# Expert stage: weight loads cut into pieces, and the order of token gathers and output adds on the Pool queue

A Trainium2 kernel in raw Bass, reviewed for correctness before it was run.

## The reference

~~~python
import numpy as np
import jax
import jax.numpy as jnp
def _softmax(x, axis=-1):
    return jax.nn.softmax(x, axis=axis)
def _gelu(x):
    return jax.nn.gelu(x, approximate=True)
def _silu(x):
    return jax.nn.silu(x)
def _sigmoid(x):
    return jax.nn.sigmoid(x)
def _layernorm(x, axis=-1, eps=1e-05):
    m = jnp.mean(x, axis=axis, keepdims=True)
    v = jnp.var(x, axis=axis, keepdims=True)
    return (x - m) / jnp.sqrt(v + eps)
def _scatter_add(tgt, idx, src, axis=0):
    return tgt.at[idx].add(src)
def _segment_sum(src, seg, n):
    return jax.ops.segment_sum(src, seg, n)
kernel_name = 'mk_flamingo_gated_d1_seqx_r4_29505f'
def setup_inputs(seed: int=0):
    np.random.seed(seed)
    _w = jnp.asarray
    def _rec_inputs():
        import jax
        import jax.numpy as jnp
        _rk = jax.random.key(seed)
        x = 7.22e-05 + 1 * jax.random.normal(jax.random.fold_in(_rk, 1), (8, 256, 512), jnp.float32)
        _lenS = 256 - jax.random.randint(jax.random.fold_in(_rk, 7), (8,), 0, max(1, 256 // 4) + 1, jnp.int32)
        _lenS2 = 256 - jax.random.randint(jax.random.fold_in(_rk, 8), (8,), 0, max(1, 256 // 4) + 1, jnp.int32)
        _ctx_2048P = jax.random.normal(jax.random.fold_in(_rk, 11), (8, 16, 512), jnp.float32)
        _ctx_2048c = jax.random.dirichlet(jax.random.fold_in(_rk, 511), 0.3 * jnp.ones((16,), jnp.float32), (8, 256))
        _ctx_2048t = jnp.einsum('bsk,bkd->bsd', _ctx_2048c, _ctx_2048P)
        _ctx_2048t = _ctx_2048t * jax.lax.rsqrt(jnp.mean(jnp.square(_ctx_2048t)) + 1e-12) * 0.953939
        ctx_2048 = 4.13588e-05 + 0.999923 * (_ctx_2048t + 0.3 * jax.random.normal(jax.random.fold_in(_rk, 611), (8, 256, 512), jnp.float32))
        _g = jax.random.normal(jax.random.fold_in(_rk, 9001), (2, 1), jnp.float32)
        _g = jnp.sign(_g) * jnp.maximum(jnp.abs(_g), 1.0) + (_g == 0) * 1.0
        g_xattn = _g[0]
        g_ffn = _g[1]
        return (x, ctx_2048, g_xattn, g_ffn)
    x, ctx_2048, g_xattn, g_ffn = _rec_inputs()
    def _L0_xattn_setup():
        import jax, jax.numpy as jnp
        import numpy as np
        N_HEADS = 16
        K_CH = 256 // N_HEADS
        SCALE = 1.0 / np.sqrt(K_CH)
        key = jax.random.key(seed)
        ks = jax.random.split(key, 10)
        B, C, T = (4, 256, 512)
        Cout = 256
        xavier = lambda k, o, i: jax.random.uniform(k, (o, i), jnp.float32, -1.0, 1.0) * np.sqrt(6.0 / (o + i))
        return {'x': jax.random.normal(ks[0], (B, C, T), jnp.float32), 'c': jax.random.normal(ks[1], (B, C, T), jnp.float32), 'Wq': xavier(ks[2], C, C), 'bq': jnp.zeros((C,), jnp.float32), 'Wk': xavier(ks[3], C, C), 'bk': jnp.zeros((C,), jnp.float32), 'Wv': xavier(ks[4], C, C), 'bv': jnp.zeros((C,), jnp.float32), 'Wo': xavier(ks[5], Cout, C), 'bo': jnp.zeros((Cout,), jnp.float32)}
    _L0_xattn_all = _L0_xattn_setup()
    _L0_xattn_in = {k: v for k, v in _L0_xattn_all.items() if k in ('Wq', 'bq', 'Wk', 'bk', 'Wv', 'bv', 'Wo', 'bo')}
    del _L0_xattn_all
    def _L0_ffn_setup():
        import jax, jax.numpy as jnp
        import numpy as np
        NUM_EXPERTS = 12
        TOP_K = 2
        FFN_DIM = 320
        HIDDEN = 512
        key = jax.random.key(seed)
        k0, k1, k2, k3, k4 = jax.random.split(key, 5)
        B, S, H, F, E = (4, 256, HIDDEN, FFN_DIM, NUM_EXPERTS)
        hidden_states = jax.random.normal(k0, (B, S, H), dtype=jnp.float32)
        gate_w = jax.random.normal(k1, (E, H), dtype=jnp.float32) * 0.02
        w1 = jax.random.normal(k2, (E, F, H), dtype=jnp.float32) * 0.02
        w2 = jax.random.normal(k3, (E, H, F), dtype=jnp.float32) * 0.02
        w3 = jax.random.normal(k4, (E, F, H), dtype=jnp.float32) * 0.02
        return {'hidden_states': hidden_states, 'gate_w': gate_w, 'w1': w1, 'w2': w2, 'w3': w3}
    _L0_ffn_all = _L0_ffn_setup()
    _L0_ffn_in = {k: v for k, v in _L0_ffn_all.items() if k in ('gate_w', 'w1', 'w2', 'w3')}
    del _L0_ffn_all
    return {'x': x, 'ctx_2048': ctx_2048, 'g_xattn': g_xattn, 'g_ffn': g_ffn, 'L0_xattn_Wq': _L0_xattn_in['Wq'], 'L0_xattn_bq': _L0_xattn_in['bq'], 'L0_xattn_Wk': _L0_xattn_in['Wk'], 'L0_xattn_bk': _L0_xattn_in['bk'], 'L0_xattn_Wv': _L0_xattn_in['Wv'], 'L0_xattn_bv': _L0_xattn_in['bv'], 'L0_xattn_Wo': _L0_xattn_in['Wo'], 'L0_xattn_bo': _L0_xattn_in['bo'], 'L0_ffn_gate_w': _L0_ffn_in['gate_w'], 'L0_ffn_w1': _L0_ffn_in['w1'], 'L0_ffn_w2': _L0_ffn_in['w2'], 'L0_ffn_w3': _L0_ffn_in['w3']}
def reference(x, ctx_2048, g_xattn, g_ffn, L0_xattn_Wq, L0_xattn_bq, L0_xattn_Wk, L0_xattn_bk, L0_xattn_Wv, L0_xattn_bv, L0_xattn_Wo, L0_xattn_bo, L0_ffn_gate_w, L0_ffn_w1, L0_ffn_w2, L0_ffn_w3):
    import jax
    import jax.numpy as jnp
    def _L0_xattn_ref(x, c, Wq, bq, Wk, bk, Wv, bv, Wo, bo):
        import jax, jax.numpy as jnp
        import numpy as np
        N_HEADS = 16
        K_CH = 256 // N_HEADS
        SCALE = 1.0 / np.sqrt(K_CH)
        B, C, T = x.shape
        H, K = (N_HEADS, K_CH)
        q = jnp.einsum('oc,bct->bot', Wq, x) + bq[None, :, None]
        k = jnp.einsum('oc,bct->bot', Wk, c) + bk[None, :, None]
        v = jnp.einsum('oc,bct->bot', Wv, c) + bv[None, :, None]
        q = q.reshape(B, H, K, T)
        k = k.reshape(B, H, K, -1)
        v = v.reshape(B, H, K, -1)
        scores = jnp.einsum('bhkt,bhks->bhts', q, k) * SCALE
        p = jax.nn.softmax(scores, axis=-1)
        out = jnp.einsum('bhts,bhks->bhkt', p, v)
        out = out.reshape(B, H * K, T)
        return jnp.einsum('oc,bct->bot', Wo, out) + bo[None, :, None]
    def _L0_ffn_ref(hidden_states, gate_w, w1, w2, w3):
        import jax, jax.numpy as jnp
        import numpy as np
        NUM_EXPERTS = 12
        TOP_K = 2
        FFN_DIM = 320
        HIDDEN = 512
        B, S, H = hidden_states.shape
        x = hidden_states.reshape(-1, H)
        T = x.shape[0]
        logits = x @ gate_w.T
        probs = jax.nn.softmax(logits, axis=-1)
        top_w, top_i = jax.lax.top_k(probs, TOP_K)
        top_w = top_w / jnp.sum(top_w, axis=-1, keepdims=True)
        cw = jnp.zeros((T, NUM_EXPERTS), dtype=x.dtype)
        cw = cw.at[jnp.arange(T)[:, None], top_i].add(top_w)
        out = jnp.zeros_like(x)
        for e in range(NUM_EXPERTS):
            h = jax.nn.silu(x @ w1[e].T) * (x @ w3[e].T)
            out = out + h @ w2[e].T * cw[:, e:e + 1]
        return out.reshape(B, S, H)
    x = x + jnp.tanh(g_xattn[0]) * _L0_xattn_ref(_layernorm(x, axis=-1), ctx_2048, L0_xattn_Wq, L0_xattn_bq, L0_xattn_Wk, L0_xattn_bk, L0_xattn_Wv, L0_xattn_bv, L0_xattn_Wo, L0_xattn_bo)
    x = x + jnp.tanh(g_ffn[0]) * _L0_ffn_ref(_layernorm(x, axis=-1), L0_ffn_gate_w, L0_ffn_w1, L0_ffn_w2, L0_ffn_w3)
    return x
_drawn_inputs = setup_inputs
def setup_inputs(seed=0):
    import zlib
    import numpy as np
    out = dict(_drawn_inputs(seed))
    spreads = {'L0_xattn_bq': (0.0, 0.294),
     'L0_xattn_bk': (0.0, 0.8),
     'L0_xattn_bv': (0.0, 0.1),
     'L0_xattn_bo': (0.0, 0.1)}
    factors = {}
    for name, (base, spread) in spreads.items():
        noise = np.random.default_rng([zlib.crc32(name.encode()), seed]).standard_normal(out[name].shape)
        drawn = base * np.exp(spread * noise) if base else spread * noise
        out[name] = jnp.asarray(drawn.astype(out[name].dtype))
    for name, factor in factors.items():
        out[name] = (out[name] * factor).astype(out[name].dtype)
    return out
~~~

## The kernel before

This version passed the check below.

Parts that the change does not touch are left out, as marked.

~~~python
from contextlib import ExitStack
import concourse.bass as bass
from concourse import mybir
ALU = mybir.AluOpType
ACT = mybir.ActivationFunctionType
AX_X = mybir.AxisListType.X
F32 = mybir.dt.float32
F16 = mybir.dt.float16
I32 = mybir.dt.int32
U32 = mybir.dt.uint32
U16 = mybir.dt.uint16
P = 128
EPS = 1e-5
class At:
    def __init__(self, i, mul, add):
        self.i, self.mul, self.add = i, mul, add
    def value(self, k=1, c=0):
        if self.i is None:
            return k * self.add + c
        return self.i * (k * self.mul) + (k * self.add + c)
    def before(self, n):
        return At(self.i, self.mul, self.add - n)
def wait(eng, sem, at, k, c=0, alone=None):
    if at.i is None and k * at.add + c <= 0:
        return
    assert k * at.add + c > 0, "a wait against nothing in a loop's first round"
    value = at.value(k, c)
    if alone is not None and at.i is not None:
        value = eng.to_reg(value)
        eng.wait_ge(alone, 1)
    eng.wait_ge(sem, value)
class Signals:
    def __init__(self, sem):
# ... lines 34 to 66 left out
def flamingo_kernel(nc, x, ctx_in, g_xattn, g_ffn, WqT, bq, WkT, bk, WvT, bv, WoT, bo, gateT, wall, out):
    B, C, T = x.shape
    H, DK = 16, C // 16
    CT, TT = C // P, T // P
    NE = gateT.shape[1]
    WCOL = wall.shape[2]
    FT = 3
    F = (WCOL - FT * T) // (2 * TT)
    assert -(-F // P) == FT
    FL = F - (FT - 1) * P
    TOP = 2
    TOK = B * C
    NT = TOK // P
    TILES = (TOP * TOK + NE * (P - 1)) // P
    SCALE = DK ** -0.5
    ZW = H * T // P
    G = H // 2
    SHIFT = 64.0
    PARTS = 3
    GROUPS, GH = H // 4, 4
    RING = 4
    UM = H * TT // 2
    Z_LEAST, Z_MOST = 1e-20, 1e30
    HOT = TOP * NT // 4
    LO = 2048.0
    TR = 4
    EB = 4
    HB = 2 * (FT - 1) + 1
    assert 2 * FL == P
    W2 = TT * 2 * F
    WS, HS = 256.0, 16.0
    WQ = WCOL // 4
    q_dram = nc.dram_tensor("q_parts", [2, C, T], F16).ap()
    k_dram = nc.dram_tensor("k_parts", [2, C, T], F16).ap()
    z_dram = nc.dram_tensor("inverse_sums", [GH, GROUPS, T], F32).ap()
    shift_dram = nc.dram_tensor("shift_rows", [H, T], F16).ap()
    xn_dram = nc.dram_tensor("tokens_normed", [TOK, 2 * T], F16).ap()
    w_dram = nc.dram_tensor("weight_parts", [NE, P, 2, WCOL], F16).ap()
    x_v = x.rearrange("b (m p) t -> b p m t", p=P)
    c_v = ctx_in.rearrange("b (m p) t -> b p m t", p=P)
    out_v = out[0:TOK].rearrange("(b m p) t -> b p m t", b=B, p=P)
    top = ExitStack()
    with top:
        def sb(name, shape, dt=F32, stack=top):
            return stack.enter_context(nc.sbuf_tensor(name, shape, dt))
        def sem(name):
            return top.enter_context(nc.semaphore(name))
# ... lines 114 to 117 left out
        below = sb("below", [P, P])
        gate = sb("gate", [P, TT, NE])
        lgT = sb("lgT", [NE, C])
        logits = sb("logits", [P, NT * NE])
# ... lines 122 to 125 left out
        bad = sb("bad", [P, 1], U16)
        maxima = sb("maxima", [P, H * TT])
        shift_t = sb("shift_t", [H * TT, P], F16)
        neg_half = sb("neg_half", [P, CT])
        wf = [sb(f"wf{i}", [P, WQ], F32) for i in range(2)]
# ... lines 131 to 139 left out
        Q = [sb(f"Q{i}", [P, G, T], F16, att) for i in range(2)]
        K = [sb(f"K{i}", [P, G, T], F16, att) for i in range(2)]
        V = [sb(f"V{i}", [P, TT, H, 2 * DK], F32, att) for i in range(2)]
# ... lines 143 to 173 left out
        W = sb("W", [P, EB * 2 * WCOL], F16)
# ... lines 175 to 221 left out
        S = [top.enter_context(nc.psum_tensor(f"S{i}", [P, 2 * T], F32)) for i in range(2)]
        O = [top.enter_context(nc.psum_tensor(f"O{i}", [P, T], F32)) for i in range(2)]
        MA = top.enter_context(nc.psum_tensor("MA", [P, T], F32))
        MC = top.enter_context(nc.psum_tensor("MC", [P, T], F32))
# ... lines 226 to 240 left out
        s_done = sem("s_done")
        def both_runs(eng, attention):
            attention(eng, fast, False)
            eng.wait_ge(s_bad, 1)
            with eng.If(eng.value_load(bad[0:1, 0:1], min_val=0, max_val=1) > 0):
                attention(eng, slow, True)
# ... lines 247 to 261 left out
        A_USES = {n: k for k, n in enumerate(("k0", "k1", "q0", "q1", "v0", "v1"))}
        C_USES = {n: k for k, n in enumerate(("o0", "o1", "t0", "t1", "lg", "lt"))}
        NA, NCU = len(A_USES), len(C_USES)
        EXTRA = {3: "k0", 4: "k1", 5: "q0", 7: "q1", 8: "o0", 9: "v0", 10: "o1", 11: "v1", 12: "t0", 13: "t1",
                 14: "lg", 15: "lt"}
        ON_AT, XN2_AT, SPLIT_AT = 6, 11, 6
        OZ = 16 * 4 * GH
        VS = GROUPS * TT
        def quarters(t):
# ... lines 271 to 280 left out
            experts = [e if isinstance(e, At) else At(None, 0, e) for e in experts]
            return [(v, experts[n // 4], n % 4) for n, v in enumerate(steps)]
        def slots(eng, slot):
            slot(eng, At(None, 0, 0), 0, True, False, False)
            slot(eng, At(None, 0, 1), 1, True, True, False)
            with eng.Fori(0, (B - 2) // 2) as i:
                slot(eng, At(i, 2, 2), 0, True, True, True)
                slot(eng, At(i, 2, 3), 1, True, True, True)
            slot(eng, At(None, 0, B), 0, False, True, True)
            slot(eng, At(None, 0, B + 1), 1, False, False, True)
        s_r = sem("s_r")
        s_wexp = sem("s_wexp")
        s_rank = sem("s_rank")
        s_tab = sem("s_tab")
        s_tok = sem("s_tok")
        s_table = sem("s_table")
        s_wr = sem("s_wr")
        s_wf = [sem(f"s_wf{i}") for i in range(2)]
        s_whi, s_wlo = sem("s_whi"), sem("s_wlo")
        s_wst = [sem(f"s_wst{i}") for i in range(2)]
        s_hi = sem("s_hi")
        s_lo = sem("s_lo")
        s_xg = [sem(f"s_xg{i}") for i in range(TR)]
        s_xt = sem("s_xt")
        s_xT = sem("s_xT")
        s_h1 = sem("s_h1")
        s_h = sem("s_h")
        s_silu = sem("s_silu")
        s_hh = sem("s_hh")
        s_ht = sem("s_ht")
        s_hT = sem("s_hT")
        s_y = sem("s_y")
        s_yo = sem("s_yo")
        def tiles(eng, step):
            first = TR - 1
            rounds = (TILES - first - 1) // TR
            for n in range(first):
                step(eng, At(None, 0, n), n)
            with eng.Fori(0, rounds) as i:
                for n in range(first, first + TR):
                    step(eng, At(i, TR, n), n)
            for n in range(first + rounds * TR, TILES):
                step(eng, At(None, 0, n), n)
        s_add = sem("s_add")
        s_stored = sem("s_stored")
        s_spare = sem("s_spare")
        ranks, hots = [0], []
        block = top.enter_context(nc.Block())
        @block.sync
        def _(sp):
            sp.dma_start(w4[:, 0, :, :], WkT.rearrange("(k p) n -> p k n", p=P)).then_inc(s_const, 16)
            def attention(sp, g, guard):
                sp.sem_inc(g.oz, 16)
                sp.sem_inc(g.xnst, 16)
                def load_batch(b, par):
                    sp.dma_start(ctx_sb[par][:, :, :],
                                 c_v[bass.ds(b.value(), 1)].rearrange("b p m t -> p (b m) t")).then_inc(g.xc, 16)
                    sp.dma_start(res[:, bass.ds(b.value(CT * T), CT * T)].rearrange("p (m t) -> p m t", m=CT),
                                 x_v[bass.ds(b.value(), 1)].rearrange("b p m t -> p (b m) t")).then_inc(g.xc, 16)
                def slot(sp, t, par, a, b_, c):
                    if b_ and guard:
                        bb = t.before(1)
# ... lines 343 to 390 left out
                    if c:
                        bc = t.before(2)
                        wait(sp, g.c_free, bc, NCU, C_USES["o1"] + 2, s_bog)
                        sp.dma_start(out_v[bass.ds(bc.value(), 1)].rearrange("b p m t -> p (b m) t"),
                                     res[:, bass.ds(bc.value(CT * T), CT * T)].rearrange("p (m t) -> p m t", m=CT))\
                            .then_inc(g.outst, 16)
                        wait(sp, g.x2l, bc, 1, 1, s_bog)
                        dst = xn_dram[bass.ds(bc.value(C), C)].rearrange("(m p) (h t) -> p h m t", p=P, h=2)
                        sp.dma_start(dst, xs2[:, :, :, :]).then_inc(g.xnst, 16)
                slots(sp, slot)
                sp.wait_ge(g.xnst, 16 * B + 16)
                sp.wait_ge(g.outst, 16 * B)
            both_runs(sp, attention)
            sp.sem_inc(s_stored, 1)
            sp.wait_ge(s_pool_c, 5)
            for n in range(TT):
                sp.dma_start(out[TOK:TOK + P, n * P:(n + 1) * P], ones[:, :]).then_inc(s_spare, 16)
            for n in range(2):
                sp.wait_ge(s_wst[n], 16 * 2 * (NE - 1))
            for e in range(EB // 2, NE):
                if e == EB:
                    sp.wait_ge(s_table, 2)
                if e >= EB:
                    end = sp.value_load(table[0:1, TILES + e - EB:TILES + e - EB + 1], min_val=1,
                                        max_val=TILES + 1)
                    sp.wait_ge(s_y, end)
                if e == NE - 1:
                    for n in range(2):
                        sp.wait_ge(s_wst[n], 16 * 2 * NE)
                sp.wait_ge(s_wr, 16 * e)
                sp.dma_start(W[:, (e % EB) * 2 * WCOL:(e % EB + 1) * 2 * WCOL],
                             w_dram[e].rearrange("p h n -> p (h n)")).then_inc(s_wr, 16)
            sp.wait_ge(s_wr, 16 * NE)
        @block.gpsimd
        def _(pool):
            pool.memset(ident[:, :], 0.0).then_inc(s_pool_c, 1)
            pool.memset(ones[:, :], 1.0).then_inc(s_pool_c, 1)
            pool.memset(neg_half[:, :], -0.5).then_inc(s_pool_c, 1)
            pool.wait_ge(s_pool_c, 3)
            pool.affine_select(out=ident[:, :], in_=ident[:, :], compare_op=ALU.not_equal, fill=1.0, base=0,
                               pattern=[[-1, P]], channel_multiplier=1).then_inc(s_pool_c, 1)
            pool.affine_select(out=below[:, :], in_=ones[:, :], compare_op=ALU.is_gt, fill=0.0, base=0,
                               pattern=[[1, P]], channel_multiplier=-1).then_inc(s_pool_c, 1)
            pool.wait_ge(s_pool_c, 5)
            pool.tensor_copy(ident16[:, :], ident[:, :]).then_inc(s_vone, 1)
            for i in range(2):
                pool.memset(V[i][:, :, :, DK:2 * DK], 1.0).then_inc(s_vone, 1)
            pool.iota(iota_i[:, :], pattern=[[1, P]], base=0, channel_multiplier=0).then_inc(s_num, 1)
            pool.iota(tok_i[:, :], pattern=[[0, TOP], [P, NT]], base=0, channel_multiplier=1).then_inc(s_num, 1)
            pool.memset(keep_et[:, :], 1.0).then_inc(s_num, 1)
            pool.wait_ge(s_num, 3)
# ... lines 442 to 466 left out
                        wait(pool, g.veps2, bc, 1, 1)
                        pool.tensor_tensor(rstd2[:, :], veps2[:, :], neg_half[:, :], ALU.pow).then_inc(g.rstd2, 1)
                        wait(pool, g.x2h, bc, 1, 1)
                        pool.tensor_tensor(xs2[:, 1], xn2[:, :, :], xs2[:, 0], ALU.subtract).then_inc(g.x2l, 1)
                slots(pool, slot)
            both_runs(pool, attention)
            pool.wait_ge(s_hot, 1)
            for n, values in enumerate((w_hi, w_lo)):
                pool.tensor_tensor(til_w[:, :, n, :], til_tok[:, :, 0, :],
                                   values[:, :].unsqueeze(2).to_broadcast([P, TOP * NT, TILES]), ALU.mult)\
                    .then_inc(s_tilw, 1)
            pool.wait_ge(s_tok, 1)
            def gather(j):
                if j >= TR:
                    pool.wait_ge(s_xt, j - TR + 1)
                pool.indirect_dma_start(out=xg[j % TR][:, :], out_offset=None, in_=xn_dram[:, :],
                                        in_offset=bass.IndirectOffsetOnAxis(ap=slot_tok[:, j:j + 1], axis=0))\
                    .then_inc(s_xg[j % TR], 16)
            for j in range(TR):
                gather(j)
            pool.wait_ge(s_tok, 2)
            pool.wait_ge(s_spare, 16 * TT)
            pool.wait_ge(s_stored, 1)
            for j in range(TILES):
                pool.wait_ge(s_yo, j + 1)
                if j >= 1:
                    pool.wait_ge(s_add, 16 * j)
                pool.indirect_dma_start(out=out[:, :],
                                        out_offset=bass.IndirectOffsetOnAxis(ap=slot_out[:, j:j + 1], axis=0),
                                        in_=yo[j % TR][:, :], in_offset=None, compute_op=ALU.add)\
                    .then_inc(s_add, 16)
                if j + TR < TILES:
                    gather(j + TR)
            pool.wait_ge(s_add, 16 * TILES)
        @block.scalar
        def _(act):
            act.dma_start(bv_r, bv.rearrange("(a n) -> a n", a=1)).then_inc(s_rowc, 16)
            for n, g_ in enumerate((g_xattn, g_ffn)):
                act.dma_start(g_r[:, n:n + 1], g_.rearrange("(a n) -> a n", a=1)).then_inc(s_rowc, 16)
            for dst, src in ((bq_c, bq), (bk_c, bk), (bo_c, bo)):
                act.dma_start(dst, src).then_inc(s_const2, 16)
            for n, src in enumerate((WqT, WvT, WoT)):
                act.dma_start(w4[:, n + 1, :, :], src.rearrange("(k p) n -> p k n", p=P)).then_inc(s_const2, 16)
            act.dma_start(gate[:, :, :], gateT.rearrange("(k p) n -> p k n", p=P)).then_inc(s_const2, 16)
            act.wait_ge(s_bias, 2)
            act.activation(tg_c, cols[:, 4 * CT + 2:4 * CT + 4], ACT.Tanh).then_inc(s_tanh, 1)
            def shift_rows(stacks, factor):
                for r0 in (64 * s + 32 for s in range(2)):
                    act.activation(stacks[0][r0:r0 + 32, :, :].rearrange("p g t -> p (g t)"),
                                   ones[r0:r0 + 32, 0:1].to_broadcast([32, G * T]), ACT.Copy, scale=factor)\
                        .then_inc(s_rows[0], 1)
            def load_quarter(e, c):
                act.dma_start(wf[c % 2][:, :], wall[bass.ds(e.value(), 1), :, c * WQ:(c + 1) * WQ]
                              .rearrange("e p n -> p (e n)")).then_inc(s_wf[c % 2], 16)
            def store_quarter(e, c):
                wait(act, s_wlo, e, 4, c + 1, s_bias)
                act.dma_start(w_dram[bass.ds(e.value(), 1), :, :, c * WQ:(c + 1) * WQ]
                              .rearrange("e p h n -> p (e h) n"), wp[c % 2][:, :, :]).then_inc(s_wst[c % 2], 16)
                e, c = (e, c + 2) if c < 2 else (e.before(-1), c - 2)
                if e.i is not None or e.add < NE:
                    load_quarter(e, c)
            def attention(act, g, guard):
# ... lines 529 to 534 left out
                def slot(act, t, par, a, b_, c):
                    splits = [] if guard else quarters(t)
                    if not b_:
                        for _, e, c in splits:
                            store_quarter(e, c)
                        return
                    b = t.before(1)
                    for u in range(2 * VS):
                        wait(act, g.full, b, 2 * VS, u + 1)
                        wait(act, g.pv, b, VS, u // 2 - RING // 2 + 1)
                        act.activation(prob[:, u % RING, :], S[u % 2][:, :], ACT.Exp, scale=SCALE).then_inc(g.exp, 1)
                        for v, e, c in splits:
                            if u == 2 * min(v + 2, VS - 1) + 1:
                                store_quarter(e, c)
                slots(act, slot)
                act.wait_ge(g.pv, B * VS)
                act.wait_ge(g.oz, OZ * B + 16)
            both_runs(act, attention)
            for n in range(2):
                act.wait_ge(s_wst[n], 16 * 2 * (NE - 1))
            for e in range(EB // 2):
                if e >= 1:
                    act.wait_ge(s_wr, 16 * e)
                act.dma_start(W[:, e * 2 * WCOL:(e + 1) * 2 * WCOL], w_dram[e].rearrange("p h n -> p (h n)"))\
                    .then_inc(s_wr, 16)
            act.wait_ge(s_wexp, 1)
            act.activation(el[:, :], dl[:, :], ACT.Exp).then_inc(s_wexp, 1)
            act.activation(warm[:, :], ones[:, 0:1], ACT.Silu)
            def gate_tile(act, j, n):
                wait(act, s_h1, j, 1, 1)
                if n >= 2:
                    wait(act, s_hh, j, 1, -1)
                act.activation(act1[n % 2][:, :], h1_ps, ACT.Silu, scale=1.0 / WS).then_inc(s_silu, 1)
            def hi_part(act, j, n):
                wait(act, s_hh, j, 1, 1)
                if n >= 2:
                    wait(act, s_ht, j, 1, -1)
                act.activation(hs[n % 2][:, 0:F], hh[n % 2][:, :], ACT.Copy).then_inc(s_hi, 1)
            def weigh(act, j, n):
                wait(act, s_y, j, 1, 2)
                if n >= TR:
                    wait(act, s_add, j, 16, 16 - 16 * TR)
                act.activation(yo[n % TR][:, :], y_ps[:, :], ACT.Copy, scale=slot_w[:, bass.ds(j.value(), 1)])\
                    .then_inc(s_yo, 1)
            def step(act, j, n):
                gate_tile(act, j, n)
                hi_part(act, j, n)
                if n >= 1:
                    weigh(act, j.before(1), n - 1)
                if j.i is None and 1 <= j.add <= 2:
                    store_quarter(At(None, 0, NE - 1), j.add + 1)
            act.wait_ge(s_tok, 3)
            tiles(act, step)
            weigh(act, At(None, 0, TILES - 1), TILES - 1)
        @block.vector
        def _(dve):
            def split_projections(ns):
                for n in ns:
                    dve.tensor_scalar(w4s[:, 0, n], w4[:, n], WS, None, ALU.mult).then_inc(s_w4, 1)
                    dve.wait_ge(s_w4, 2 * n + 1)
                    dve.scalar_tensor_tensor(out=w4s[:, 1, n], in0=w4[:, n], scalar=WS, in1=w4s[:, 0, n],
                                             op0=ALU.mult, op1=ALU.subtract).then_inc(s_w4, 1)
            dve.wait_ge(s_const, 16)
            split_projections((0,))
# ... lines 599 to 602 left out
            def done(ins):
                steps[0] += 1
                ins.then_inc(s_r, 1)
                return steps[0]
            def then(n):
                dve.wait_ge(s_r, n)
# ... lines 609 to 615 left out
            def split_quarter(e, c):
                wait(dve, s_wf[c % 2], e, 16 * 2, 16 * (c // 2 + 1), s_tanh)
                wait(dve, s_wst[c % 2], e, 16 * 2, 16 * (c // 2), s_tanh)
                dve.tensor_scalar(wp[c % 2][:, 0], wf[c % 2][:, :], WS, None, ALU.mult).then_inc(s_whi, 1)
                wait(dve, s_whi, e, 4, c + 1)
                dve.scalar_tensor_tensor(out=wp[c % 2][:, 1], in0=wf[c % 2][:, :], scalar=WS,
                                         in1=wp[c % 2][:, 0], op0=ALU.mult, op1=ALU.subtract).then_inc(s_wlo, 1)
            def attention(dve, g, guard):
                dve.sem_inc(g.c_free, 1)
# ... lines 625 to 630 left out
                def slot(dve, t, par, a, b_, c):
# ... lines 632 to 651 left out
                    if c:
                        wait(dve, g.zl, bc, 16, 16)
                        if not guard:
                            for n, (bound, op) in enumerate(((Z_LEAST, ALU.is_ge), (Z_MOST, ALU.is_le))):
                                wait(dve, g.ok, bc, 2, 1 + n)
                                dve.scalar_tensor_tensor(out=ok[:, :], in0=zl[:, :], scalar=bound,
                                                         in1=ok[:, :], op0=op, op1=ALU.mult).then_inc(g.ok, 1)
                        dve.reciprocal(zr[:, :], zl[:, :]).then_inc(g.rz, 1)
                        if not (a or b_) and not guard:
# ... lines 661 to 676 left out
                    for v in range(VS):
# ... lines 678 to 682 left out
                        if t.i is None and t.add == 0 and not guard and v == SPLIT_AT:
                            split_projections((2, 3))
                            dve.wait_ge(s_tanh, 1)
                            dve.tensor_scalar(bog_c, bo_c, tg_c[:, 0:1], None, ALU.mult).then_inc(s_bog, 1)
                            dve.tensor_scalar(tgs_c, tg_c[:, 0:1], 1.0 / WS, None, ALU.mult).then_inc(s_bog, 1)
                            dve.wait_ge(s_bog, 2)
                        if t.i is None and t.add == 0 and not guard and v == 2:
                            dve.wait_ge(s_const2, 16 * NCONST2)
                            split_projections((1,))
                        if a and v == 2:
                            wait(dve, g.rstd, t, 1, 1)
                            wait(dve, g.xl, t, 1)
                            for m in range(CT):
                                dve.tensor_scalar(xn[:, m, :], rest(t, m), mv[:, m, 0:1], rstd[:, m:m + 1],
                                                  ALU.subtract, ALU.mult).then_inc(g.xn, 1)
                            wait(dve, g.xn, t, CT, CT)
                            dve.tensor_copy(xs[:, 0], xn[:, :, :]).then_inc(g.xh, 1)
                        if c and v == ON_AT:
                            wait(dve, g.oz, bc, OZ, OZ + 16)
                            wait(dve, g.ol, bc, 1, 1)
                            if a:
                                wait(dve, g.kl, t, 1, 1)
                            dve.tensor_tensor(on[:, :, :], oc[:, :, :], zc[:, :, :], ALU.mult).then_inc(g.on, 1)
                            wait(dve, g.on, bc, 1, 2)
                            dve.tensor_copy(os_[:, 0], on[:, :, :]).then_inc(g.oh, 1)
# ... lines 708 to 732 left out
                        if c and what in C_USES:
                            wait(dve, g.c_full, bc, NCU, C_USES[what] + 1)
                            if what[0] == "o":
                                m = int(what[1])
                                wait(dve, g.xb, bc, CT, m + 1)
                                dve.scalar_tensor_tensor(out=rest(bc, m), in0=MC[:, :], scalar=tgs_c,
                                                         in1=rest(bc, m), op0=ALU.mult, op1=ALU.add).then_inc(g.c_free, 1)
                            elif what[0] == "t":
                                dve.tensor_copy(xT2[:, int(what[1]), :], MC[:, :]).then_inc(g.c_free, 1)
# ... lines 742 to 753 left out
                        if c and v == XN2_AT:
                            wait(dve, g.rstd2, bc, 1, 1)
                            wait(dve, g.xnst, bc, 16, 16)
                            for m in range(CT):
                                dve.tensor_scalar(xn2[:, m, :], rest(bc, m), mv2[:, m, 0:1], rstd2[:, m:m + 1],
                                                  ALU.subtract, ALU.mult).then_inc(g.xn2, 1)
                            wait(dve, g.xn2, bc, CT, CT)
                            dve.tensor_copy(xs2[:, 0], xn2[:, :, :]).then_inc(g.x2h, 1)
# ... lines 762 to 806 left out
            then(last)
            last = done(dve.tensor_tensor_scan(upto_et[:, :], keep_et[:, :], count_et[:, :], 0.0, ALU.mult, ALU.add))
            then(last)
            last = done(dve.tensor_tensor(prev_et[:, :], upto_et[:, :], count_et[:, :], ALU.subtract))
# ... lines 811 to 817 left out
            then(last)
            last = done(dve.tensor_tensor_scan(endt[:, :], ones[:, 0:NE], ntl[:, :], 0.0, ALU.mult, ALU.add))
            then(last)
            last = done(dve.tensor_tensor(startt[:, :], endt[:, :], ntl[:, :], ALU.subtract))
            then(last)
            last = done(dve.scalar_tensor_tensor(
                out=prev_et[:, :].rearrange("p (e n) -> p e n", e=NE),
                in0=startt[:, :].unsqueeze(2).to_broadcast([P, NE, NT]), scalar=float(P),
                in1=prev_et[:, :].rearrange("p (e n) -> p e n", e=NE), op0=ALU.mult, op1=ALU.add))
            then(last)
            last = done(dve.tensor_tensor(slot_e[:, :, :], MA[:, 0:NT * NE].rearrange("p (n e) -> p n e", e=NE),
                                          prev_et[:, :].rearrange("p (e n) -> p n e", e=NE), ALU.add))
            then(last)
            for k in range(TOP):
                last = done(dve.tensor_tensor(slot_m[:, k], onehot[:, k], slot_e[:, :, :], ALU.mult))
            then(last)
            last = done(dve.tensor_reduce(slot_f[:, :], slot_m[:, :, :, :].rearrange("p k n e -> p (k n) e"), AX_X,
# ... lines 835 to 844 left out
            PAIRS = TOP * NT
# ... lines 846 to 849 left out
            last = done(dve.tensor_tensor(til_tok[:, :, 1, :], til_tok[:, :, 0, :],
                                          tok_f[:, :].unsqueeze(2).to_broadcast([P, PAIRS, TILES]), ALU.mult))
            for n in range(0, PAIRS, HOT):
                hots.append(done(dve.tensor_tensor(
                    row_hot[:, n:n + HOT, :], iota_f[:, :].unsqueeze(1).to_broadcast([P, HOT, P]),
                    row_f[:, n:n + HOT].unsqueeze(2).to_broadcast([P, HOT, P]), ALU.is_equal)))
            dve.wait_ge(s_tab, 1)
            tab = MC[:, 0:2 * TILES].rearrange("p (k n) -> p k n", k=2)
            dve.tensor_copy(slot_tok[:, :], tab[:, 1]).then_inc(s_tok, 1)
            last = done(dve.tensor_scalar(slot_pad[:, :], tab[:, 0], spare[:, 0:1], spare[:, 1:2], ALU.mult, ALU.add))
            then(last)
            dve.tensor_tensor(slot_out[:, :], tab[:, 1], slot_pad[:, :], ALU.add).then_inc(s_tok, 1)
            last = done(dve.tensor_tensor(le[:, :, :], endt[:, :].unsqueeze(1).to_broadcast([P, TILES, NE]),
                                          iota_f[:, 0:TILES].unsqueeze(2).to_broadcast([P, TILES, NE]), ALU.is_le))
            then(last)
            last = done(dve.tensor_reduce(et_f[:, :], le[:, :, :], AX_X, ALU.add))
            then(last)
            last = done(dve.tensor_scalar(et_f[:, :], et_f[:, :], float(NE - 1), None, ALU.min))
            then(last)
            dve.tensor_scalar(table[:, TILES:TILES + NE], endt[:, :], 1.0, None, ALU.add).then_inc(s_table, 1)
            dve.tensor_scalar(table[:, 0:TILES], et_f[:, :], 1.0, 16.0, ALU.add, ALU.mult).then_inc(s_table, 1)
            dve.wait_ge(s_tab, 2)
            last = done(dve.tensor_scalar(slot_w[:, :], MA[:, TILES:2 * TILES], 1.0 / (LO * WS * HS), None, ALU.mult))
            then(last)
            dve.scalar_tensor_tensor(out=slot_w[:, :], in0=MA[:, 0:TILES], scalar=1.0 / (WS * HS), in1=slot_w[:, :],
                                     op0=ALU.mult, op1=ALU.add).then_inc(s_tok, 1)
            def x_out(dve, j, n):
                wait(dve, s_xt, j, 1, 1)
                if n >= 2:
                    wait(dve, s_h, j, 1, -1)
                dve.tensor_copy(xT[n % 2][:, :, :], xt_ps.rearrange("p (k n) -> p k n", n=P)).then_inc(s_xT, 1)
            def step(dve, j, n):
                par = n % 2
                wait(dve, s_silu, j, 1, 1)
                if n >= 1:
                    wait(dve, s_ht, j, 1, -1)
                wait(dve, s_h, j, 1, 1)
                dve.scalar_tensor_tensor(out=hh[par][:, :], in0=h3_ps, scalar=HS / WS, in1=act1[par][:, :],
                                         op0=ALU.mult, op1=ALU.mult).then_inc(s_hh, 1)
                if n < TILES - 1:
                    x_out(dve, At(j.i, j.mul, j.add + 1), n + 1)
# ... lines 891 to 901 left out
            x_out(dve, At(None, 0, 0), 0)
            tiles(dve, step)
        @block.tensor
        def _(pe):
# ... lines 906 to 910 left out
            def attention(pe, g, guard):
                def scores(b, par, v):
                    g4, st = divmod(v, TT)
                    if v == 0:
                        wait(pe, g.qk, b, 16 * 4 * PARTS, 16 * 4 * PARTS)
# ... lines 916 to 924 left out
                def row_maxima(b, par):
                    wait(pe, g.qk, b, 16 * 4 * PARTS, 16 * 4 * PARTS)
                    wait(pe, g.exp, b, 2 * VS)
                    for u in range(UM):
                        h = u // (TT // 2)
                        r0 = 64 * (h % 2)
                        wait(pe, g.top, b, UM, u - 1)
                        for n in range(2):
                            tt = 2 * (u % (TT // 2)) + n
                            last = pe.matmul(S[u % 2][:, n * T:(n + 1) * T],
                                             Q[par][r0:r0 + PARTS * DK, h // 2, tt * P:(tt + 1) * P],
# ... lines 936 to 938 left out
                    wait(pe, g.os, b, GROUPS, 0, s_bias)
                    pe.transpose(O[0][0:H * TT, 0:P], maxima[:, :], ident[:, :]).then_inc(g.turned, 1)
                    wait(pe, g.shld, b, 32, 32)
                def values(b, par, v):
# ... lines 943 to 955 left out
                PASSES = ((0, 0), (1, 0), (0, 1))
# ... lines 957 to 985 left out
                def output(b, what):
# ... lines 987 to 990 left out
                    elif what[0] == "t":
                        m = int(what[1])
                        wait(pe, g.xn2, b, CT, m + 1)
                        for k in range(TT):
                            last = pe.transpose(MC[:, k * P:(k + 1) * P], xn2[:, m, k * P:(k + 1) * P], ident[:, :])
                    elif what == "lt":
# ... lines 997 to 999 left out
                    else:
                        for k in range(TT):
                            last = pe.matmul(MC[0:NE, 0:C], gate[:, k, :], xT2[:, :, k * P:(k + 1) * P],
                                             start=(k == 0), stop=(k == TT - 1))
                    last.then_inc(g.c_full, 1)
                def slot(pe, t, par, a, b_, c):
# ... lines 1006 to 1039 left out
                    pe.wait_ge(s_r, hots[n // HOT])
                last = pe.matmul(MC[:, 0:2 * TILES], row_hot[:, n, :], til_tok[:, n, :, :].rearrange("p k n -> p (k n)"),
                                 start=(n == 0), stop=(n == TOP * NT - 1))
            last.then_inc(s_tab, 1)
            pe.wait_ge(s_tilw, 2)
            for n in range(TOP * NT):
                last = pe.matmul(MA[:, 0:2 * TILES], row_hot[:, n, :], til_w[:, n, :, :].rearrange("p k n -> p (k n)"),
                                 start=(n == 0), stop=(n == TOP * NT - 1))
            last.then_inc(s_tab, 1)
            pe.wait_ge(s_table, 2)
            pe.sem_inc(s_y, 1)
            def turn_x(j, n):
                pe.wait_ge(s_xg[n % TR], At(j.i, j.mul // TR, j.add // TR).value(16, 16))
                wait(pe, s_xT, j, 1)
                for k in range(2 * TT):
                    last = pe.transpose(xt_ps[:, k * P:(k + 1) * P], xg[n % TR][:, k * P:(k + 1) * P], ident16[:, :])
                last.then_inc(s_xt, 1)
            def weights_of(j):
                landed = pe.value_load(table[0:1, bass.ds(j.value(), 1)], min_val=16, max_val=16 * NE)
                return landed, ((landed - 16) & (16 * (EB - 1))) * (2 * WCOL // 16)
            def hidden(j, par, off):
                for n, (ps, full) in enumerate(((h1_ps, s_h1), (h3_ps, s_h))):
                    for k in range(TT):
                        for xp, w in ((0, 0), (0, 1), (1, 0)):
                            last = pe.matmul(ps, xT[par][:, xp * TT + k, :],
                                             W[:, bass.ds(off + (w * WCOL + (2 * k + n) * F), F)],
                                             start=(k == 0 and (xp, w) == (0, 0)),
                                             stop=(k == TT - 1 and (xp, w) == (1, 0)))
                    last.then_inc(full, 1)
            def turn_h(j, par):
                wait(pe, s_lo, j, 1, 1)
                wait(pe, s_hT, j, 1)
                for k in range(HB):
                    c = (F + FL if k % 2 else 0) + k // 2 * P if k < HB - 1 else F - FL
                    last = pe.transpose(ht_ps[:, k * P:(k + 1) * P], hs[par][:, c:c + P], ident16[:, :])
                last.then_inc(s_ht, 1)
            def down(j, par, off):
                wait(pe, s_hT, j, 1, 1)
# ... lines 1078 to 1080 left out
                for n, (block, rows_, k, w) in enumerate(products):
                    last = pe.matmul(y_ps[:, :], hT[par][0:rows_, block, :],
                                     W[0:rows_, bass.ds(off + (w * WCOL + W2 + k * T), T)],
                                     start=(n == 0), stop=(n == len(products) - 1))
                last.then_inc(s_y, 1)
            def step(pe, j, n):
                if n >= 1:
                    _, off_before = weights_of(j.before(1))
                landed, off = weights_of(j)
                pe.wait_ge(s_wr, landed)
                wait(pe, s_xT, j, 1, 1)
                if n >= 1:
# ... lines 1093 to 1098 left out
            turn_x(At(None, 0, 0), 0)
            tiles(pe, step)
            turn_h(At(None, 0, TILES - 1), (TILES - 1) % 2)
            down(At(None, 0, TILES - 1), (TILES - 1) % 2, weights_of(At(None, 0, TILES - 1))[1])
def kernel(**inputs):
# ... lines 1104 to 1108 left out
    NE, F, T = w1.shape
    FT = -(-F // P)
# ... lines 1111 to 1127 left out
    args = [nc.dram_tensor(k, v.shape, mybir.dt.from_np(v.dtype), kind="ExternalInput").ap()
            for k, v in arrays.items()]
    B, C, T = a["x"].shape
    out = nc.dram_tensor("out", [B * C + P, T], F32, kind="ExternalOutput").ap()
# ... lines 1132 to 1135 left out
~~~

## The change

Each expert's weight block is now fetched from `w_dram` as `PIECES = 4` column slices instead of one large DMA, so that other DMAs can interleave. `s_wr` and the tile table are rescaled to 64 per expert to match. On the Pool queue each gather for a later tile is issued ahead of the output accumulation, which trails by `LAG = 2` tiles, so prefetching tokens no longer waits for the newest expert output.

~~~diff
--- before.py
+++ after.py
@@ -89,8 +89,10 @@
     Z_LEAST, Z_MOST = 1e-20, 1e30
     HOT = TOP * NT // 4
     LO = 2048.0
     TR = 4
+    LAG = 2
+    PIECES = 4
     EB = 4
     HB = 2 * (FT - 1) + 1
     assert 2 * FL == P
     W2 = TT * 2 * F
@@ -320,8 +322,14 @@
                 for n in range(first, first + TR):
                     step(eng, At(i, TR, n), n)
             for n in range(first + rounds * TR, TILES):
                 step(eng, At(None, 0, n), n)
+        def load_expert(eng, e):
+            flat = w_dram[e].rearrange("p h n -> p (h n)")
+            step = 2 * WCOL // PIECES
+            for n in range(PIECES):
+                at = (e % EB) * 2 * WCOL + n * step
+                eng.dma_start(W[:, at:at + step], flat[:, n * step:(n + 1) * step]).then_inc(s_wr, 16)
         s_add = sem("s_add")
         s_stored = sem("s_stored")
         s_spare = sem("s_spare")
         ranks, hots = [0], []
@@ -416,12 +424,11 @@
                     sp.wait_ge(s_y, end)
                 if e == NE - 1:
                     for n in range(2):
                         sp.wait_ge(s_wst[n], 16 * 2 * NE)
-                sp.wait_ge(s_wr, 16 * e)
-                sp.dma_start(W[:, (e % EB) * 2 * WCOL:(e % EB + 1) * 2 * WCOL],
-                             w_dram[e].rearrange("p h n -> p (h n)")).then_inc(s_wr, 16)
-            sp.wait_ge(s_wr, 16 * NE)
+                sp.wait_ge(s_wr, 16 * PIECES * e)
+                load_expert(sp, e)
+            sp.wait_ge(s_wr, 16 * PIECES * NE)
         @block.gpsimd
         def _(pool):
             pool.memset(ident[:, :], 0.0).then_inc(s_pool_c, 1)
             pool.memset(ones[:, :], 1.0).then_inc(s_pool_c, 1)
@@ -481,23 +488,26 @@
                     pool.wait_ge(s_xt, j - TR + 1)
                 pool.indirect_dma_start(out=xg[j % TR][:, :], out_offset=None, in_=xn_dram[:, :],
                                         in_offset=bass.IndirectOffsetOnAxis(ap=slot_tok[:, j:j + 1], axis=0))\
                     .then_inc(s_xg[j % TR], 16)
-            for j in range(TR):
-                gather(j)
-            pool.wait_ge(s_tok, 2)
-            pool.wait_ge(s_spare, 16 * TT)
-            pool.wait_ge(s_stored, 1)
-            for j in range(TILES):
+            def add(j):
                 pool.wait_ge(s_yo, j + 1)
                 if j >= 1:
                     pool.wait_ge(s_add, 16 * j)
                 pool.indirect_dma_start(out=out[:, :],
                                         out_offset=bass.IndirectOffsetOnAxis(ap=slot_out[:, j:j + 1], axis=0),
                                         in_=yo[j % TR][:, :], in_offset=None, compute_op=ALU.add)\
                     .then_inc(s_add, 16)
+            for j in range(TR):
+                gather(j)
+            pool.wait_ge(s_tok, 2)
+            pool.wait_ge(s_spare, 16 * TT)
+            pool.wait_ge(s_stored, 1)
+            for j in range(TILES + LAG):
                 if j + TR < TILES:
                     gather(j + TR)
+                if j >= LAG:
+                    add(j - LAG)
             pool.wait_ge(s_add, 16 * TILES)
         @block.scalar
         def _(act):
             act.dma_start(bv_r, bv.rearrange("(a n) -> a n", a=1)).then_inc(s_rowc, 16)
@@ -553,11 +563,10 @@
             for n in range(2):
                 act.wait_ge(s_wst[n], 16 * 2 * (NE - 1))
             for e in range(EB // 2):
                 if e >= 1:
-                    act.wait_ge(s_wr, 16 * e)
-                act.dma_start(W[:, e * 2 * WCOL:(e + 1) * 2 * WCOL], w_dram[e].rearrange("p h n -> p (h n)"))\
-                    .then_inc(s_wr, 16)
+                    act.wait_ge(s_wr, 16 * PIECES * e)
+                load_expert(act, e)
             act.wait_ge(s_wexp, 1)
             act.activation(el[:, :], dl[:, :], ACT.Exp).then_inc(s_wexp, 1)
             act.activation(warm[:, :], ones[:, 0:1], ACT.Silu)
             def gate_tile(act, j, n):
@@ -866,9 +875,9 @@
             then(last)
             last = done(dve.tensor_scalar(et_f[:, :], et_f[:, :], float(NE - 1), None, ALU.min))
             then(last)
             dve.tensor_scalar(table[:, TILES:TILES + NE], endt[:, :], 1.0, None, ALU.add).then_inc(s_table, 1)
-            dve.tensor_scalar(table[:, 0:TILES], et_f[:, :], 1.0, 16.0, ALU.add, ALU.mult).then_inc(s_table, 1)
+            dve.tensor_scalar(table[:, 0:TILES], et_f[:, :], 1.0, 16.0 * PIECES, ALU.add, ALU.mult).then_inc(s_table, 1)
             dve.wait_ge(s_tab, 2)
             last = done(dve.tensor_scalar(slot_w[:, :], MA[:, TILES:2 * TILES], 1.0 / (LO * WS * HS), None, ALU.mult))
             then(last)
             dve.scalar_tensor_tensor(out=slot_w[:, :], in0=MA[:, 0:TILES], scalar=1.0 / (WS * HS), in1=slot_w[:, :],
@@ -1054,10 +1063,11 @@
                 for k in range(2 * TT):
                     last = pe.transpose(xt_ps[:, k * P:(k + 1) * P], xg[n % TR][:, k * P:(k + 1) * P], ident16[:, :])
                 last.then_inc(s_xt, 1)
             def weights_of(j):
-                landed = pe.value_load(table[0:1, bass.ds(j.value(), 1)], min_val=16, max_val=16 * NE)
-                return landed, ((landed - 16) & (16 * (EB - 1))) * (2 * WCOL // 16)
+                one = 16 * PIECES
+                landed = pe.value_load(table[0:1, bass.ds(j.value(), 1)], min_val=one, max_val=one * NE)
+                return landed, ((landed - one) & (one * (EB - 1))) * (2 * WCOL // one)
             def hidden(j, par, off):
                 for n, (ps, full) in enumerate(((h1_ps, s_h1), (h3_ps, s_h))):
                     for k in range(TT):
                         for xp, w in ((0, 0), (0, 1), (1, 0)):
~~~

## The check

The check is the build for the chip, then a run in the instruction-level simulator with its race detector on. The run must end, and the outputs must be finite and agree with the reference within bounds. The ways it can end:

A. it passes
B. a data race: two accesses to the same memory (SBUF, PSUM or DRAM) that nothing orders, a PSUM bank conflict among them
C. a semaphore race: a wait that different increments can meet, or an increment or clear that is not ordered with a wait and can change what the wait sees
D. deadlock or hang: instructions wait on each other for ever, whether the build finds the cycle, the simulator stops, or the run times out
E. NaN or inf turns up in an output or on the way
F. wrong values: finite, but they differ from the reference by more than the check allows
G. a read of memory that was never written or still holds another tile's data, or an access out of bounds
H. the build refuses the kernel: no space, an operand or instruction that the hardware rules do not allow, or a check of the builder such as low-precision accumulation
I. the chip stops the program with an error

## The review, before the run

Sizes: TOK = 2048, NT = 16, WCOL = 4096, TILES = (4096 + 1524)//128 = 43, TR = EB = 4, NE = 12.

**Weight pieces, safe.**
- `step = 2*WCOL//PIECES` is 2048, and four slices cover the 8192 columns of a W slot exactly.
- Each expert adds 4 × 16 = 64 to `s_wr`. Every issue waits for `16 * PIECES * e`, so only one expert's pieces are in flight. A threshold of 64(e+1) needs all four to land, and the handover from Activation (e = 0, 1) to SP (e ≥ 2) keeps this. No partial count can satisfy a wait.
- The table holds (et+1)·64, at most 768, which equals `max_val=one * NE`.
- The offset is (64·et & 192)·128 = (et % 4)·8192, as before.
- W slot reuse still waits on `s_y` through `table[TILES + e - EB]`, which is not rescaled and should not be. The `s_wst` waits are unchanged.

**Pool order, progress.**
- Gathers are 0..3 and then 4..42. Adds are 0..42, issued at j = 2..44.
- At trip j, `gather(j+4)` needs `turn_x(j)`. The tiles that must drain before it need output adds several tiles older than add(j-3), which is already issued.
- add(j-2) needs weigh(j-2), whose gathers are already issued. No cycle appears.

**xg ring, safe.** `gather(j)` still waits `s_xt >= j-TR+1`, and each `s_xg` semaphore has one gather in flight.

**out, safe.** Adds remain serial through `pool.wait_ge(s_add, 16 * j)`, after `s_spare` and `s_stored`.

**yo ring, least trusted.** Activation writes `yo[n % TR]` in `weigh`, and the accumulate DMA of tile j reads it. Reuse needs add(j-4) complete. The guard is `if n >= TR: wait(act, s_add, j, 16, 16 - 16 * TR)`, where n is a Python index, not the tile.

`tiles` starts its loop at `first = TR - 1 = 3`, with body n = 3..6. The call is `weigh(act, j.before(1), n - 1)`, so the index is 2, 3, 4, 5. For indices 2 and 3 the wait is absent on every trip, including i ≥ 1, where the tiles are 4i+2 and 4i+3 and the buffers have been used before.

In the old order this was covered indirectly:
- weigh(4i+2) follows `gate_tile(4i+3)`, which needs hidden(4i+3), turn_x(4i+3) and gather(4i+3).
- The old Pool loop issued gather(4i+3) after add(4i-1), whose wait `s_add >= 16(4i-1)` proves add(4i-2) finished.
- Tile 4i+3 was covered the same way by gather(4i+4).

The new order removes that chain:
- gather(4i+3) is issued at trip 4i-1, when the last add issued is 4i-4. That proves completion only through add(4i-5).
- Even gather(4i+4) precedes add(4i-2) in Pool order. The first gather that follows proof of add(4i-2) is gather(4i+6), which is not needed before weigh(4i+2).
- The preceding explicit wait, in weigh(4i+1), asks for 16(4i-2), which covers adds 0..4i-3 and stops one short.

Concretely, weigh(6) writes `yo[2]`. weigh(5) has waited for `s_add >= 32`, which is adds 0 and 1. add(2), which reads `yo[2]`, is not known to be complete. weigh(7) and `yo[3]` against add(3) are the same.

No other visible path reaches Activation: only `weigh` and Pool wait on `s_add`, while PE, DVE and SP do not. Issue order on the Pool queue does not show that a DMA has finished reading.

In real time add(2) starts about three tiles before weigh(6), so the values would probably still be right. A detector that works by ordering should report the DMA read of `yo` against the Activation write. One that credits increments already seen could let it through.

**Numerics, shapes, build.** Arithmetic on the data is unchanged. Table values are small integers, exact in fp32. No new buffers are allocated.

Chances: A 0.19, B 0.73, C 0.03, D 0.02, E 0.003, F 0.015, G 0.005, H 0.005, I 0.002.

Forecast: B.

## The result

The version failed with a data race.

~~~text
RaceCondition: Single-core race (core 0)
WRITE(yo2) without proper synchronization with prior op READ(yo2) that updates s_add to 48, but this WRITE only waited on s_add >= 32. The prior op is SDMA packets on SWDGE queue 0 (qPoolDynamic) engines 0,1,2,3,4,5,6,7,8,9,10,11,12,13,14,15 (#11 on engine 0).
Prior Instruction I-1191 :  PL DMACopy out=[dt.float32@out_set:[[512, 2176], [1, 512]]] in=[dt.float32@yo2_set:[[512, 128], [1, 512]], dt.uint32@slot_out_set+2:[[43, 128], [1, 1]], R[Pool_last_index_1189]] queue=qPoolDynamic mode=Copy oob_is_err=True cce_op=AluOpType.add single_packet=False ant_dge_precooked=False  update:S[s_add]+=16
Current Instruction I-2983 : ACT Activation out=[dt.float32@yo2_set:[[512, 128], [1, 512]]] in=[dt.float32@O0_set:[[512, 128], [1, 512]], 0, dt.float32@slot_w_set:R[Activation_tmp_2981][[43, 128], [1, 1]], 0] func=ActivationFunctionType.Copy  update:S[s_yo]++1
~~~

## The repair

A later version passed the same check. Against the failing version:

~~~diff
--- before.py
+++ after.py
@@ -324,18 +324,19 @@
             for n in range(first + rounds * TR, TILES):
                 step(eng, At(None, 0, n), n)
         def load_expert(eng, e):
             flat = w_dram[e].rearrange("p h n -> p (h n)")
             step = 2 * WCOL // PIECES
             for n in range(PIECES):
                 at = (e % EB) * 2 * WCOL + n * step
                 eng.dma_start(W[:, at:at + step], flat[:, n * step:(n + 1) * step]).then_inc(s_wr, 16)
         s_add = sem("s_add")
+        s_landed = sem("s_landed")
         s_stored = sem("s_stored")
         s_spare = sem("s_spare")
         ranks, hots = [0], []
         block = top.enter_context(nc.Block())
         @block.sync
         def _(sp):
             sp.dma_start(w4[:, 0, :, :], WkT.rearrange("(k p) n -> p k n", p=P)).then_inc(s_const, 16)
             def attention(sp, g, guard):
                 sp.sem_inc(g.oz, 16)
@@ -476,29 +477,31 @@
                         wait(pool, g.x2h, bc, 1, 1)
                         pool.tensor_tensor(xs2[:, 1], xn2[:, :, :], xs2[:, 0], ALU.subtract).then_inc(g.x2l, 1)
                 slots(pool, slot)
             both_runs(pool, attention)
             pool.wait_ge(s_hot, 1)
             for n, values in enumerate((w_hi, w_lo)):
                 pool.tensor_tensor(til_w[:, :, n, :], til_tok[:, :, 0, :],
                                    values[:, :].unsqueeze(2).to_broadcast([P, TOP * NT, TILES]), ALU.mult)\
                     .then_inc(s_tilw, 1)
+            pool.sem_inc(s_landed, TR)
             pool.wait_ge(s_tok, 1)
             def gather(j):
                 if j >= TR:
                     pool.wait_ge(s_xt, j - TR + 1)
                 pool.indirect_dma_start(out=xg[j % TR][:, :], out_offset=None, in_=xn_dram[:, :],
                                         in_offset=bass.IndirectOffsetOnAxis(ap=slot_tok[:, j:j + 1], axis=0))\
                     .then_inc(s_xg[j % TR], 16)
             def add(j):
                 pool.wait_ge(s_yo, j + 1)
                 if j >= 1:
                     pool.wait_ge(s_add, 16 * j)
+                    pool.sem_inc(s_landed, 1)
                 pool.indirect_dma_start(out=out[:, :],
                                         out_offset=bass.IndirectOffsetOnAxis(ap=slot_out[:, j:j + 1], axis=0),
                                         in_=yo[j % TR][:, :], in_offset=None, compute_op=ALU.add)\
                     .then_inc(s_add, 16)
             for j in range(TR):
                 gather(j)
             pool.wait_ge(s_tok, 2)
             pool.wait_ge(s_spare, 16 * TT)
             pool.wait_ge(s_stored, 1)
@@ -575,20 +578,19 @@
                     wait(act, s_hh, j, 1, -1)
                 act.activation(act1[n % 2][:, :], h1_ps, ACT.Silu, scale=1.0 / WS).then_inc(s_silu, 1)
             def hi_part(act, j, n):
                 wait(act, s_hh, j, 1, 1)
                 if n >= 2:
                     wait(act, s_ht, j, 1, -1)
                 act.activation(hs[n % 2][:, 0:F], hh[n % 2][:, :], ACT.Copy).then_inc(s_hi, 1)
             def weigh(act, j, n):
                 wait(act, s_y, j, 1, 2)
-                if n >= TR:
-                    wait(act, s_add, j, 16, 16 - 16 * TR)
+                wait(act, s_landed, j, 1, 1)
                 act.activation(yo[n % TR][:, :], y_ps[:, :], ACT.Copy, scale=slot_w[:, bass.ds(j.value(), 1)])\
                     .then_inc(s_yo, 1)
             def step(act, j, n):
                 gate_tile(act, j, n)
                 hi_part(act, j, n)
                 if n >= 1:
                     weigh(act, j.before(1), n - 1)
                 if j.i is None and 1 <= j.add <= 2:
                     store_quarter(At(None, 0, NE - 1), j.add + 1)
~~~

## Which parts matter

Each of these was run through the same check:

- only the part of the repair at lines 333 to 333 (from `s_stored = sem("s_stored")`) of the failing version: failed with a data race, as before
- the repair without its part at lines 485 to 485 (from `pool.wait_ge(s_tok, 1)`) of the failing version: deadlocked ("DeadlockException: Deadlock detected! / simulate(): machine quiescent with 6 timeline(s) still parked — deadlock: /   core 0 I-1172: parked on SemWait { wait: SyncWait { sync_type: semaphore, id: 246, ant_name: Some("s_yo"), wait_mode: sem_ge_imm, wait_value: Some(1), wait_reg: None }, receive_overhead_ns: 8 }")
- the repair without its part at lines 496 to 496 (from `pool.indirect_dma_start(out=out[:, :],`) of the failing version: deadlocked ("DeadlockException: Deadlock detected! / simulate(): machine quiescent with 5 timeline(s) still parked — deadlock: /   core 0 I-10797: parked on SemWait { wait: SyncWait { sync_type: semaphore, id: 248, ant_name: Some("s_landed"), wait_mode: sem_ge_reg, wait_value: None, wait_reg: Some("Activation_tmp_2990") }, receive_overhead_ns: 4 }")
- the repair without its part at lines 584 to 585 (from `if n >= TR:`) of the failing version: failed with a data race, as before

## Why

**The missing wait.** Activation fills a ring of `TR = 4` buffers `yo[n % TR]` in `weigh`. The accumulating DMA in Pool's `add(j)` reads them. Tile j may reuse a buffer only after the add of tile j-4 is complete. The guard is `if n >= TR: wait(act, s_add, j, 16, 16 - 16 * TR)`. Here n is the Python index with which the loop body was traced, not the tile.

`tiles` traces its loop body with n = 3 to 6. `step` calls `weigh(act, j.before(1), n - 1)`, so the indices are 2, 3, 4 and 5. Indices 2 and 3 get no `s_add` wait on any trip. The first trip covers tiles 2 to 5 and the second covers tiles 6 to 9, so tiles 6 and 7 reuse `yo[2]` and `yo[3]` unguarded. The guard cannot simply be dropped. For indices 2 and 3 the constant would be -16 and 0, and `wait` asserts that it is positive in a loop.

**The message.** Tile 2's add reads `yo2`, as `slot_out_set+2` shows, and its completion takes `s_add` to 48. The next write of that buffer is weigh(6). The last explicit `s_add` wait before it is in weigh(5), 16·5 + 16 - 64 = 32, which proves adds 0 and 1 only. These are the 48 and the 32 that the tool prints.

**Why the earlier version passed.** Pool's trip j ran the add of tile j and then `gather(j + TR)`. Gather 7 therefore came after the add of tile 3, whose wait is `s_add >= 48`. Activation's `gate_tile` for tile 7 needs `hidden`, `x_out`, `turn_x` and that gather, and it precedes weigh(6). The missing wait was supplied by this chain.

After the change, trip j issues `gather(j + TR)` and then `add(j - LAG)`. Gather 7 is issued on trip 3, when only the add of tile 0 has been issued. That add has no `s_add` wait. The wait for 48 now stands in add(3) on trip 5, behind gather 9. The chain no longer proves anything about add(2).

**The repair.** Pool starts `s_landed` at `TR` and raises it by one in each `add(j)` with j ≥ 1, after `wait_ge(s_add, 16 * j)`. Once add(k) has raised it, it is 4 + k and adds 0 to k-1 are complete. Activation's `wait(act, s_landed, j, 1, 1)` needs j + 1, so k ≥ j - 3, which means adds through j-4. The constant is positive at every traced index, so the wait needs no guard. This is a cure: every reuse now waits for a completed DMA.

**The partial runs.**
- Declaring the semaphore alone, or leaving out the change in `weigh`, races as before.
- Without `pool.sem_inc(s_landed, TR)` the run deadlocks. In Activation's code weigh(0) waits for `s_landed >= 1` before the activation that raises `s_yo`. In Pool's code add(0) waits for `s_yo >= 1` and stands ahead of add(1), which holds the first increment of `s_landed`. Each waits for the other.
- Without `pool.sem_inc(s_landed, 1)` the count stays at 4. In tile order the first `weigh` to need 5 is weigh(4), which is in the loop body; the printed wait on `s_landed` is by register, as loop waits are. Nothing raises the count.

The starting credit, the increment in `add` and the new wait in `weigh` are needed together. `PIECES`, `load_expert`, the table factor and `LAG` are the same in the repaired version that passed, so they need no repair. The reordering exposed the fault, but its order is kept.

**Not settled.** The runs do not separate adding the `s_landed` wait from removing the old guarded one. Keeping both is not run. The tool printed one pair; the race on `yo[3]` follows from the same arithmetic and was not reported.

## On a chip

It can do harm on a chip: the Trainium skill's DMA page says that a DMA's data movement is known to be finished only when its full semaphore increment has arrived. Nothing would then stop Activation from overwriting `yo[2]` while the add of tile 2 still reads it, and tile 6's values could be added to tile 2's rows. Whether the timing would let it happen is not shown; this rests on the code and that page.

## The review in hindsight

The forecast was right, and it named the pair that the tool printed: `yo[2]`, weigh(6), and a wait of 32, which does not cover add(2).

The deciding step was to read `n` in `if n >= TR` as the index traced into the loop body and list what the body gets, "the index is 2, 3, 4, 5". The second was to ask what had covered the gap before, and to follow the gather chain through the old and the new Pool order.

One claim has thin support: "add(2) starts about three tiles before weigh(6), so the values would probably still be right." The code guarantees less. Pool issues add(2) only once `s_add` reaches 32, which is the same count that releases weigh(5). If the adds fall behind, add(2) may start only about one tile before weigh(6). The hedge that a detector "could let it through" had no printed detail of the detector behind it, and it did not change the letter.

## What to carry to other kernels

When a loop body is traced once and run many times, evaluate each Python `if` on the traced index for the later trips: a guard that is right for the first use of a ring buffer can leave out the wait for every reuse. When a change moves instructions within one queue, list which waits each instruction used to follow, and check whether another engine's buffer reuse depended on them. A credit count that starts at the ring size lets the reuse wait stand on every trip, but each per-use increment must show the reader's DMA complete (here `pool.sem_inc(s_landed, 1)` does so because it comes after `wait_ge(s_add, 16 * j)`), and the starting credit and the increments must both be there: here, leaving out either one deadlocked the run.
